# Grouped-query cross-attention with rotary embedding, then a routed sign-weight feed-forward layer

A Trainium2 kernel in raw Bass, and a series of changes to it. Each change is traced through the code, then its result is given.

The work is cut into slots, and each engine's `slot` function interleaves its part of the projections of one head group, the attention of the previous group and, in some slots, one feed-forward tile. The tensor engine transposes and multiplies into PSUM banks, the Scalar and Vector engines evacuate results as high and low float32r parts, GPSIMD does the low parts of the weights, the fills and the gathers, and the Sync engine issues most of the loads. In a slot, attention runs over `PAIRS` pairs; `probs`, `smax`, `ssum` and `srec` have two slots each, chosen by `p % 2`. A feed-forward tile passes through one PSUM bank, `b.bank`, in the steps transpose, logits, route, input scales, output scales and product. All order between engines, and much of it within one engine, comes from explicit semaphores whose counts are mostly computed from the slot number `s.U`, the pair `p` or the tile `f`.

## The inputs

The reference program's inputs, by name, type and shape:

~~~text
x: float32 [32, 64, 512]
ctx_4096: float32 [32, 64, 512]
pos_BxS2: int32 [32, 64]
mask_BxSxS2_ik0: int32 [32, 64, 64]
L0_xattn_Wq: float32 [512, 4096]
L0_xattn_Wk: float32 [512, 1024]
L0_xattn_Wv: float32 [512, 1024]
L0_xattn_Wo: float32 [4096, 512]
L0_ffn_weight: float32 [512, 512]
L0_ffn_bias: float32 [512]
L0_ffn_gate_w: float32 [8, 512]
L0_ffn_in_channel_scale: float32 [8, 512]
L0_ffn_out_channel_scale: float32 [8, 512]
~~~

## The kernel

This version passes the check below. Parts that the changes do not touch are left out, as marked.

~~~python
import concourse.bass as bass
from concourse import mybir
from contextlib import ExitStack
F32 = mybir.dt.float32
F32R = mybir.dt.float32r
I32 = mybir.dt.int32
ALU = mybir.AluOpType
ACT = mybir.ActivationFunctionType
AX = mybir.AxisListType
def attention_ffn(nc, x, ctx_in, pos, mask, wq, wk, wv, wo, ffn_w, ffn_bias, gate_w, in_scale, out_scale,
                  rope, out):
    B, S, E = x.shape
    D = 128
    H, KVH = wq.shape[1] // D, wk.shape[1] // D
    HG = H // KVH
    NE = gate_w.shape[0]
    MAXPOS = rope.shape[0]
    P = 128
    EC = E // P
    QT = 4
    TILES = B * S // P
    PAIRS = TILES // QT
    BT = PAIRS * P
    SLOTS = QT * KVH
    KQ = 1 + HG
    PROJ = KQ + 1
    CH = PROJ + HG
    RING = 5
    WRING = 3
    TJ = 2
    SCALE = float(D) ** -0.5
    MASKED = -1.0e9 / SCALE
    EPS = 1e-5
    STREAM = [0, 1, 2, 3, 6, 4, 7, 5, 8, 9]
    PLACE = [STREAM.index(c) for c in range(CH)]
# ... lines 36 to 44 left out
    with stack:
        def sb(name, shape, dt=F32):
            return stack.enter_context(nc.sbuf_tensor(name, shape, dt))
        def sem(name):
            return stack.enter_context(nc.semaphore(name))
# ... lines 50 to 56 left out
        qT = sb("qT", [P, HG // 2, 2 * BT])
        kT = sb("kT", [P, BT])
        vT = sb("vT", [P, BT])
        v_hi, v_lo = (sb(n, [P, PAIRS, D], F32R) for n in ("v_hi", "v_lo"))
        oT_hi, oT_lo = (sb(n, [P, PAIRS, HG, P], F32R) for n in ("oT_hi", "oT_lo"))
        scores = sb("scores", [P, PAIRS, 2 * P])
        msk = sb("msk", [P, PAIRS, P], I32)
        probs = sb("probs", [P, 2, 2, 2, S])
        pT_hi, pT_lo = (sb(n, [P, 2, 2 * P], F32R) for n in ("pT_hi", "pT_lo"))
        swp = sb("swp", [P, 2, BT])
        rot = sb("rot", [P, BT])
        ident = sb("ident", [P, P])
        smax = sb("smax", [P, 2, 4])
        ssum = sb("ssum", [P, 2, 4])
        srec = sb("srec", [P, 2, 4])
        c_tile, x_tile, f_tile, fT = (sb(n, [P, E]) for n in ("c_tile", "x_tile", "f_tile", "fT"))
        rows = sb("rows", [P, 2 * P])
        pos_i = sb("pos_i", [P, TILES], I32)
        pos_f, pos_w = sb("pos_f", [P, TILES]), sb("pos_w", [P, TILES])
        pos_one, pos_first = sb("pos_one", [P, 1], I32), sb("pos_first", [P, PAIRS], I32)
        s_stat, s_mv = sb("s_stat", [P, PAIRS, 6]), sb("s_mv", [P, PAIRS, 2])
        s_var, s_rstd = sb("s_var", [P, PAIRS]), sb("s_rstd", [P, PAIRS])
        half = sb("half", [P, PAIRS])
        x_stat, f_stat = sb("x_stat", [P, 6]), sb("f_stat", [P, 6])
        x_mv, f_mv = sb("x_mv", [P, 2]), sb("f_mv", [P, 2])
# ... lines 82 to 95 left out
        chunk = [stack.enter_context(nc.psum_tensor(f"chunk{i}", [P, 512], F32)) for i in range(3)]
        sc_ps, tr_ps, aux = (stack.enter_context(nc.psum_tensor(n, [P, 512], F32)) for n in ("sc_ps", "tr_ps", "aux"))
        o_ps = [stack.enter_context(nc.psum_tensor(f"o_ps{i}", [P, 512], F32)) for i in range(2)]
        C_BANK, X_BANK = [aux, sc_ps, tr_ps, o_ps[0]], [chunk[0], chunk[2], o_ps[1], aux]
        ROWS_BANK, SGN_BANK, GATE_BANK = [sc_ps, tr_ps], [sc_ps, tr_ps, o_ps[0], aux], o_ps[1]
        x_first = [x_tile, f_tile, fT, y]
        class FfnBuffers:
            def __init__(self, stat, mv, var, rstd, bank, tile, tile_T, route, routeT, rexp, rmax, rsum, rrec, xs_hi, xs_lo, y):
                self.stat, self.mv, self.var, self.rstd = stat, mv, var, rstd
                self.bank, self.tile, self.tile_T = bank, tile, tile_T
# ... lines 106 to 117 left out
        OUT_BANK = [0, 1, 2, 0]
        PROJ_BANK = [1, 2, 0, 1, 2, 1]
# ... lines 120 to 144 left out
        LAST_STEPS = 8
        block = stack.enter_context(nc.Block())
        class Slot:
            def __init__(self, q, g, ffn, intake, residual=False):
                self.q, self.g = q, g
                self.U = q * KVH + g
                n = self.U if isinstance(self.U, int) else None
                self.number = n
                self.proj = n is None or n < SLOTS
                self.attn = n is None or 1 <= n <= SLOTS
                self.wo = n is None or n >= 2
                self.first_attn, self.first_proj = n == 1, n == 0
                self.after_last = n == SLOTS + 1
                self.ffn, self.intake, self.residual = ffn, intake, residual
                self.side = side = q % 2
                self.wo_side = side if not isinstance(g, int) or g >= 2 else 1 - side
                self.new_mask = isinstance(g, int) and g == 0 and (n is None or 0 < n < SLOTS)
        def last_tile(p):
            return TILES - PAIRS + p, PAIRS + p, at_end[p]
        def run_slots(eng, slot, last_step):
            quarter(eng, slot, 0, False, True)
            with eng.Fori(1, QT - 1) as q:
                quarter(eng, slot, q, True, True)
            quarter(eng, slot, QT - 1, True, False)
            slot(Slot(QT, 0, False, False))
            last_slot = Slot(QT, 1, False, False)
            for turn in range(PAIRS + LAST_STEPS - 1):
# ... lines 172 to 182 left out
        def tile_in(s, i):
            return (s.q + 1) * PAIRS + i, (1 - s.side) * PAIRS + i
        def jobs_of(s):
            i = s.g - TJ
            t = tile_in(s, i if s.residual else s.g if isinstance(s.g, int) else s.g - PAIRS) if s.intake else None
            f = ((s.q - 1) * PAIRS + i, (1 - s.side) * PAIRS + i) if s.ffn else None
            return t, f, tile_in(s, i) if s.residual else None
        def one(tile):
            return slice(tile, tile + 1) if isinstance(tile, int) else bass.ds(tile, 1)
        def span(start, n):
            return slice(start, start + n) if isinstance(start, int) else bass.ds(start, n)
        def row(buffer, tile):
            return buffer[:, one(tile), :].rearrange("p a n -> p (a n)")
        def row_of(dram, t):
            return dram[bass.ds(t, 1)].rearrange("a p n -> (a p) n")
        def by_chunk(bank):
            return bank[:, :].rearrange("p (c n) -> p c n", n=P)
        def flat(ap):
            return ap.rearrange("p c n -> p (c n)")
        def flat2(buffer):
            return buffer[:, :, :].rearrange("p b n -> p (b n)")
        def wait_alone(eng, semaphore, count):
            eng.wait_ge(semaphore, count)
            eng.sem_inc(waits_passed, 1)
        @block.sync
        def _(sp):
            def load_tile(t):
                sp.wait_ge(c_tr, t)
                sp.dma_start(c_tile[:, :], row_of(ctx_t, t)).then_inc(c_in, 16)
                sp.wait_ge(x_tr, t)
                sp.dma_start(x_tile[:, :], row_of(x_t, t)).then_inc(x_in, 16)
            def load_weights(s):
                for n in range(CH):
# ... lines 216 to 229 left out
                    else:
                        sp.dma_start(raw[:, r, :], wo[bass.ts(grp * HG + (c - PROJ), D), :]).then_inc(raw_in[r], 16)
            def load_mask(q):
                for h in range(2):
                    sp.dma_start(msk[h * S:(h + 1) * S, :, :].rearrange("s n (b t) -> s n b t", b=2),
                                 mask_t[bass.ds(q * PAIRS, PAIRS)].rearrange("n s b t -> s n b t")).then_inc(mask_in, 16)
            def load_constants():
                load_mask(0)
                sp.dma_start(fw, ffn_w.rearrange("(c p) n -> p c n", p=P)).then_inc(fw_in, 16)
                sp.wait_ge(zeros_ok, 4)
                sp.dma_start(gate_raw[0:NE, :], gate_w).then_inc(gate_in, 16)
                for k in range(3):
                    sp.dma_start(in_raw[32 * k:32 * k + NE, :], in_scale).then_inc(sc_in, 16)
                    sp.dma_start(out_raw[32 * k:32 * k + NE, :], out_scale).then_inc(sc_in, 16)
                sp.dma_start(bias_b[:, :], ffn_bias.rearrange("(a n) -> a n", a=1).to_broadcast([P, E])).then_inc(bias_in, 16)
            def slot(s):
                if s.number == 1:
# ... lines 247 to 254 left out
                if s.number == SLOTS:
                    for h in range(HG):
                        n = s.U * CH + h
                        sp.wait_ge(wsplit_lo, n - RING + 1)
                        sp.dma_start(raw[:, n % RING, :], wo[bass.ts((KVH - 1) * HG + h, D), :]).then_inc(raw_in[n % RING], 16)
            sp.dma_start(pos_i[:, :], pos.rearrange("(n b) s -> (b s) n", b=2),
                         allow_slow_non_contiguous=True).then_inc(pos_in, 16)
            for p in range(PAIRS):
                sp.dma_start(c_first[:, p, :], row_of(ctx_t, p)).then_inc(c_first_in[p], 16)
            run_slots(sp, slot, lambda s, step, p: None)
        @block.gpsimd
        def _(pool):
            def gather_rows(dst, positions):
                return nc.gpsimd.indirect_dma_start(dst, None, rope, bass.IndirectOffsetOnAxis(ap=positions, axis=0))
            nc.gpsimd.memset(ident[:, :], 0.0).then_inc(ident_ok, 1)
            pool.wait_ge(ident_ok, 1)
            nc.gpsimd.affine_select(out=ident[:, :], in_=ident[:, :], compare_op=ALU.not_equal, fill=1.0,
                                    base=0, pattern=[[-1, P]], channel_multiplier=1).then_inc(ident_ok, 1)
            nc.gpsimd.memset(half[:, :], -0.5).then_inc(consts, 1)
            wait_alone(pool, pos_first_ok, 1)
            for p in range(PAIRS):
                gather_rows(rows_first[:, p, :], pos_first[:, p:p + 1]).then_inc(rows_first_in, 16)
            for zeros in (gate_raw[:, :], in_raw[:, :], out_raw, route[:, :],
                          pT_hi[:, :, :].bitcast(F32), pT_lo[:, :, :].bitcast(F32)):
                nc.gpsimd.memset(zeros, 0.0).then_inc(zeros_ok, 1)
            pool.wait_ge(consts, 1)
            pool.wait_ge(x_st3, PAIRS)
            nc.gpsimd.tensor_tensor(s_rstd[:, :], s_var[:, :], half[:, :], ALU.pow).then_inc(x_st4, PAIRS)
            def split_lo(s, n):
                c = STREAM[n] if s.proj else PROJ + n
                pool.wait_ge(wsplit_hi, s.U * CH + n + 1)
                if c < PROJ:
                    hi, lo = flat(w_hi[:, c % WRING, :, :]), flat(w_lo[:, c % WRING, :, :])
                else:
                    hi, lo = wo_hi[:, c - PROJ, :], wo_lo[:, c - PROJ, :]
                nc.gpsimd.tensor_tensor(lo, raw[:, n % RING, :], hi.bitcast(F32), ALU.subtract).then_inc(wsplit_lo, 1)
            def gather(t):
                wait_alone(pool, pos_ok, t + 1)
                gather_rows(rows[:, :], pos_one[:, :]).then_inc(rows_in, 16)
            def x_root(t):
                pool.wait_ge(x_st3, t + 1)
                nc.gpsimd.tensor_tensor(x_rstd[:, :], x_var[:, :], half[:, 0:1], ALU.pow).then_inc(x_st4, 1)
            def f_root(f, b):
                pool.wait_ge(f_st3, f + 1)
                nc.gpsimd.tensor_tensor(b.rstd, b.var, half[:, 0:1], ALU.pow).then_inc(f_st4, 1)
            def add_bias(f, place):
                pool.wait_ge(fn_ok, f + 1)
                nc.gpsimd.tensor_tensor(row(acc, place), row(acc, place), bias_b[:, :], ALU.add).then_inc(biased, 1)
            def xs_lo_split(f, b):
                pool.wait_ge(xs_h, f + 1)
                nc.gpsimd.tensor_tensor(b.xs_lo, b.tile_T, b.xs_hi.bitcast(F32), ALU.subtract).then_inc(xs_l, 1)
            def add_residual(f, place, b):
                wait_alone(pool, y_mul, f + 1)
                nc.gpsimd.tensor_tensor(b.y, b.y, row(acc, place), ALU.add).then_inc(y_ok, 1)
            def slot(s):
                t, f, residual = jobs_of(s)
# ... lines 311 to 323 left out
                if s.first_proj:
                    wait_alone(pool, rows_tr, PAIRS)
                    nc.gpsimd.memset(scores[:, :, :], MASKED).then_inc(fill_ok, 1)
                if s.ffn:
                    xs_lo_split(f[0], in_slot)
                if s.proj:
                    for n in range(7, CH):
                        split_lo(s, n)
                if s.ffn:
                    add_residual(*f, in_slot)
                if s.number == 1:
                    pool.wait_ge(bias_in, 16)
                if s.new_mask:
                    wait_alone(pool, shifted, s.U * PAIRS)
                    nc.gpsimd.memset(scores[:, :, :], MASKED).then_inc(fill_ok, 1)
                if s.number == SLOTS:
                    for n in range(HG):
                        split_lo(s, n)
            def last_step(s, step, p):
                f, place, b = last_tile(p)
                if step == 0 and p == 0:
                    wait_alone(pool, roped, SLOTS * KQ)
                    nc.gpsimd.memset(swp[:, 0, :], 0.0).then_inc(route_ok, 1)
                if step == 0:
                    f_root(f, b)
                if step == 1:
# ... lines 350 to 356 left out
        def _(act):
            def copy(dst, src):
                return nc.scalar.activation(dst, src, ACT.Copy)
            def split_hi(s, n):
                c = STREAM[n] if s.proj else PROJ + n
                r = n % RING
                act.wait_ge(raw_in[r], 16 * ((CH // RING) * s.U + n // RING + 1))
                if c < PROJ:
                    if not (s.first_proj and c < WRING):
                        act.wait_ge(proj_done, s.U * PROJ + c - WRING + 1)
                    hi = flat(w_hi[:, c % WRING, :, :])
                else:
                    if s.wo:
                        act.wait_ge(outproj_done, (s.U - 1) * PAIRS)
                    hi = wo_hi[:, c - PROJ, :]
                copy(hi, raw[:, r, :]).then_inc(wsplit_hi, 1)
            def v_in_rows(s):
                act.wait_ge(v_tr, s.U)
                if not s.first_attn:
                    act.wait_ge(pv_done, (s.U - 1) * PAIRS)
                copy(flat2(v_hi), tr_ps[:, :]).then_inc(v_h, 1)
            def exp_pair(s, p):
                act.wait_ge(shifted, (s.U - 1) * PAIRS + p + 1)
                e = probs[:, p % 2, :, :, :].rearrange("p a b t -> p (a b t)")
                nc.scalar.activation(e, e, ACT.Exp, scale=SCALE).then_inc(exped, 1)
            def pT_hi_split(s, p):
                n = (s.U - 1) * PAIRS + p
                act.wait_ge(probs_tr, n + 1)
                if not (s.first_attn and p == 0):
                    act.wait_ge(pv_done, n)
                copy(pT_hi[0:S, 0, :], tr_ps[0:S, 0:2 * P])
                copy(pT_hi[S:P, 1, :], tr_ps[S:P, 0:2 * P]).then_inc(pT_h, 1)
            def out_hi(s, p):
                act.wait_ge(pv_done, (s.U - 1) * PAIRS + p + 1)
                if not s.first_attn:
                    act.wait_ge(outproj_done, (s.U - 2) * PAIRS + p + 1)
                copy(oT_hi[:, p, :, :].rearrange("p h (b s) -> p b h s", b=2),
                     o_ps[p % 2][:, :].rearrange("p (b h s) -> p b h s", b=2, h=HG)).then_inc(o_hi, 1)
            def swap(s, j):
                bank = chunk[PROJ_BANK[j]]
                act.wait_ge(proj_done, s.U * PROJ + j + 1)
                if j >= 2:
                    act.wait_ge(roped, s.U * KQ + j - 1)
                elif not s.first_proj:
                    act.wait_ge(roped, s.U * KQ - j)
                b = swp[:, j % 2, :]
                copy(b[0:D // 2, :], bank[D // 2:D, :])
                copy(b[D // 2:D, :], bank[0:D // 2, :]).then_inc(swapped, 1)
# ... lines 405 to 411 left out
            def c_split(t, place):
                act.wait_ge(c_tr, t + 1)
                copy(cT_hi[:, :, span(place * P, P)], by_chunk(aux)).then_inc(c_hi, 1)
            def rope_tables(t, place):
                act.wait_ge(rows_tr, t + 1)
                copy(cosT[:, span(place * P, P)], aux[:, 0:P])
                copy(sinT[:, span(place * P, P)], aux[:, P:2 * P]).then_inc(rope_ok, 1)
            def x_split(t, place):
                act.wait_ge(x_tr, t + 1)
                copy(xT_hi[:, :, span(place * P, P)], by_chunk(aux)).then_inc(x_hi, 1)
            def f_transposed(f, b):
                act.wait_ge(fn_tr, f + 1)
                copy(b.tile_T, b.bank).then_inc(fn_T, 1)
            def router_exp(f, b):
                act.wait_ge(rm_ok, f + 1)
                nc.scalar.activation(b.rexp, b.bank[:, 0:NE], ACT.Exp, bias=b.rmax, accum_out=b.rsum).then_inc(re_ok, 1)
            def route_hi(f, b):
                act.wait_ge(rt_tr, f + 1)
                copy(b.routeT, b.bank[:, 0:P]).then_inc(rt_hi, 1)
            def xs_split(f, b):
                act.wait_ge(xs_ok, f + 1)
                copy(b.xs_hi, b.tile_T).then_inc(xs_h, 1)
            def out_scales(f, b):
                act.wait_ge(osc_done, f + 1)
                if b is in_slot:
                    act.wait_ge(out_done, 16 * (f + 1))
                copy(b.y, b.bank).then_inc(osc_ok, 1)
            def store(f, b):
                act.wait_ge(y_ok, f + 1)
                nc.scalar.dma_start(row_of(out_t, f), b.y).then_inc(out_done, 16)
            def load_residual(t, place):
                nc.scalar.dma_start(row(acc, place), row_of(x_t, t)).then_inc(res_in, 16)
            def slot(s):
# ... lines 445 to 475 left out
                if s.number == SLOTS:
                    for n in range(HG):
                        split_hi(s, n)
                if s.attn:
                    pT_hi_split(s, 2)
                if s.proj:
                    swap(s, 0)
                if s.attn:
                    out_hi(s, 1)
                if s.proj:
                    split_hi(s, 3)
                    split_hi(s, 4)
                if s.ffn:
                    route_hi(f[0], in_slot)
                if s.attn:
                    pT_hi_split(s, 3)
                if s.proj:
                    swap(s, 1)
                if s.attn:
                    out_hi(s, 2)
                if s.proj:
                    split_hi(s, 5)
                    split_hi(s, 6)
                    swap(s, 2)
                if s.attn:
                    out_hi(s, 3)
                if s.proj:
                    split_hi(s, 7)
                if s.first_proj:
                    ffn_constants()
                if s.ffn:
# ... lines 507 to 519 left out
            def last_step(s, step, p):
                f, _, b = last_tile(p)
                piece = [None, f_transposed, router_exp, route_hi, xs_split, out_scales, None, store][step]
                if piece:
                    piece(f, b)
            def ffn_constants():
                act.wait_ge(gate_tr, 1)
                copy(gateT[:, :, :], by_chunk(GATE_BANK)[:, :, 0:NE]).then_inc(gate_ok, 1)
                act.wait_ge(sc_in, 16 * 6)
                copy(in_sc[:, :], in_raw[:, :]).then_inc(sc_hi, 1)
                copy(out_sc[:, :], out_raw).then_inc(sc_hi, 1)
                for c in range(EC):
                    act.wait_ge(fw_tr, c + 1)
                    copy(sgnT[:, c, :], SGN_BANK[c][:, :]).then_inc(fw_ok, 1)
            def first_quarter():
                for p in range(PAIRS):
                    act.wait_ge(c_tr, p + 1)
                    copy(cT_hi[:, :, bass.ts(p, P)], by_chunk(C_BANK[p])).then_inc(c_hi, 1)
                split_hi(first_slot, 0)
                for p in range(PAIRS):
                    act.wait_ge(x_tr, p + 1)
                    copy(xT_hi[:, :, bass.ts(p, P)], by_chunk(X_BANK[p])).then_inc(x_hi, 1)
                split_hi(first_slot, 1)
                for i in range(PAIRS // 2):
                    act.wait_ge(rows_tr, 2 * i + 2)
                    copy(cosT[:, bass.ts(i, 2 * P)], ROWS_BANK[i][:, 0:2 * P])
                    copy(sinT[:, bass.ts(i, 2 * P)], ROWS_BANK[i][:, 2 * P:4 * P]).then_inc(rope_ok, 2)
            for p in range(PAIRS):
                nc.scalar.dma_start(acc[:, p, :], row_of(x_t, p)).then_inc(x_first_in[p], 16)
# ... lines 549 to 554 left out
        def _(dve):
            def lo_of(dst, src, hi):
                return nc.vector.tensor_tensor(dst, src, hi.bitcast(F32), ALU.subtract)
            def add_out(s, p):
                dve.wait_ge(outproj_done, (s.U - 2) * PAIRS + p + 1)
                a = row(acc, s.wo_side * PAIRS + p)
                nc.vector.tensor_tensor(a, chunk[OUT_BANK[p]][:, :], a, ALU.add).then_inc(added, 1)
            def soft_a(s, p):
                n = (s.U - 1) * PAIRS + p
                if p == 0 and isinstance(s.g, int) and s.g == 1:
                    dve.wait_ge(mask_in, 32 * (s.q + 1))
                    dve.wait_ge(fill_ok, s.q + 1)
                wait_alone(dve, scores_done, n + 1)
                nc.vector.copy_predicated(
                    scores[:, p, :].rearrange("p (a n) -> p a n", a=2),
                    msk[:, p, :].unsqueeze(1).to_broadcast([P, 2, P]),
                    sc_ps[:, 0:2 * P].rearrange("p (a n) -> p a n", a=2)).then_inc(masked, 1)
                dve.wait_ge(masked, n + 1)
                mx = smax[:, p % 2, :]
                sc = scores[:, p, :].rearrange("p (a t) -> p a t", t=S)
                nc.vector.tensor_reduce(mx, sc, AX.X, ALU.max).then_inc(maxed, 1)
                dve.wait_ge(maxed, n + 1)
                if not (s.first_attn and p < 2):
                    dve.wait_ge(probs_tr, n - 1)
                nc.vector.tensor_tensor(probs[:, p % 2, :, :, :].rearrange("p a b t -> p (a b) t"), sc,
                                        mx.unsqueeze(2).to_broadcast([P, 4, S]), ALU.subtract).then_inc(shifted, 1)
            def soft_b(s, p):
                n = (s.U - 1) * PAIRS + p
                e = probs[:, p % 2, :, :, :].rearrange("p a b t -> p (a b) t")
                dve.wait_ge(exped, n + 1)
                nc.vector.tensor_reduce(ssum[:, p % 2, :], e, AX.X, ALU.add).then_inc(summed, 1)
                dve.wait_ge(summed, n + 1)
                nc.vector.reciprocal(srec[:, p % 2, :], ssum[:, p % 2, :]).then_inc(recd, 1)
                dve.wait_ge(recd, n + 1)
                nc.vector.tensor_tensor(e, e, srec[:, p % 2, :].unsqueeze(2).to_broadcast([P, 4, S]),
                                        ALU.mult).then_inc(probs_ok, 1)
            def v_lo_split(s):
                dve.wait_ge(v_h, s.U)
                lo_of(flat2(v_lo), tr_ps[:, :], flat2(v_hi)).then_inc(v_ok, 1)
            def pT_lo_split(s, p):
                dve.wait_ge(pT_h, (s.U - 1) * PAIRS + p + 1)
                lo_of(pT_lo[0:S, 0, :], tr_ps[0:S, 0:2 * P], pT_hi[0:S, 0, :])
                lo_of(pT_lo[S:P, 1, :], tr_ps[S:P, 0:2 * P], pT_hi[S:P, 1, :]).then_inc(pT_l, 1)
            def out_lo(s, p):
                dve.wait_ge(o_hi, (s.U - 1) * PAIRS + p + 1)
                lo_of(oT_lo[:, p, :, :].rearrange("p h (b s) -> p b h s", b=2),
                      o_ps[p % 2][:, :].rearrange("p (b h s) -> p b h s", b=2, h=HG),
                      oT_hi[:, p, :, :].rearrange("p h (b s) -> p b h s", b=2)).then_inc(o_lo, 1)
            def rotate(s, j):
                n = s.U * KQ + j
                k = j % 2
                here = span(s.side * BT, BT)
                if s.first_proj and j == 0:
                    dve.wait_ge(fw_sgn, EC)
                else:
                    dve.wait_ge(roped, n)
                dve.wait_ge(swapped, n + 1)
                nc.vector.tensor_tensor(rot[:, :], chunk[PROJ_BANK[j]][:, :], cosT[:, here], ALU.mult).then_inc(cos_done, 1)
                nc.vector.tensor_tensor(swp[:, k, :], swp[:, k, :], sinT[:, here], ALU.mult).then_inc(sin_done, 1)
                if s.attn and j == 0:
                    dve.wait_ge(scores_done, s.U * PAIRS)
                dve.wait_ge(cos_done, n + 1)
                dve.wait_ge(sin_done, n + 1)
                if j == 0:
                    dst, a, b = kT[:, :], rot[:, :], swp[:, k, :]
                else:
                    h = j - 1
                    dst = qT[:, h // 2, :].rearrange("p (b a s) -> p b a s", a=2, s=S)[:, :, h % 2, :]
                    a = rot[:, :].rearrange("p (b s) -> p b s", s=S)
                    b = swp[:, k, :].rearrange("p (b s) -> p b s", s=S)
                nc.vector.tensor_tensor(dst, a, b, ALU.add).then_inc(roped, 1)
            def pick_positions(t):
                dve.wait_ge(rows_tr, t)
                nc.vector.tensor_scalar(pos_one[:, :], pos_f[:, one(t)], 0.0, float(MAXPOS - 1), ALU.max, ALU.min).then_inc(pos_ok, 1)
            def tile_stats(src, stat, mv, var, st1, st2, st3, n):
                nc.vector.bn_stats(stat, src).then_inc(st1, 1)
                wait_alone(dve, st1, n + 1)
                nc.vector.bn_aggr(mv, stat).then_inc(st2, 1)
                dve.wait_ge(st2, n + 1)
                nc.vector.tensor_scalar(var, mv[:, 1:2], EPS, None, ALU.add).then_inc(st3, 1)
            def x_stats(t):
                dve.wait_ge(x_in, 16 * (t - PAIRS + 1))
                tile_stats(x_tile[:, :], x_stat[:, :], x_mv[:, :], x_var[:, :], x_st1, x_st2, x_st3, t)
            def x_norm(t):
                dve.wait_ge(x_st4, t + 1)
                nc.vector.tensor_scalar(x_tile[:, :], x_tile[:, :], x_mv[:, 0:1], x_rstd[:, :],
                                        ALU.subtract, ALU.mult).then_inc(xn_ok, 1)
            def c_lo_split(t, place):
                dve.wait_ge(c_hi, t + 1)
                lo_of(cT_lo[:, :, span(place * P, P)], by_chunk(aux), cT_hi[:, :, span(place * P, P)]).then_inc(c_lo, 1)
            def x_lo_split(t, place):
                dve.wait_ge(x_hi, t + 1)
                lo_of(xT_lo[:, :, span(place * P, P)], by_chunk(aux), xT_hi[:, :, span(place * P, P)]).then_inc(x_lo, 1)
            def f_stats(f, place, b):
                tile_stats(row(acc, place), b.stat, b.mv, b.var, f_st1, f_st2, f_st3, f)
            def f_norm(f, place, b):
                dve.wait_ge(f_st4, f + 1)
                nc.vector.tensor_scalar(b.tile, row(acc, place), b.mv[:, 0:1], b.rstd,
                                        ALU.subtract, ALU.mult).then_inc(fn_ok, 1)
            def router_max(f, b):
                dve.wait_ge(lg_done, f + 1)
                nc.vector.tensor_reduce(b.rmax, b.bank[:, 0:NE], AX.X, ALU.max, negate=True).then_inc(rm_ok, 1)
            def routing(f, b):
                dve.wait_ge(re_ok, f + 1)
                nc.vector.reciprocal(b.rrec, b.rsum).then_inc(rr_ok, 1)
                dve.wait_ge(rr_ok, f + 1)
                nc.vector.tensor_scalar(b.route[:, 0:96].rearrange("p (a n) -> p a n", n=32)[:, :, 0:NE],
                                        b.rexp.unsqueeze(1).to_broadcast([P, 3, NE]), b.rrec, None,
                                        ALU.mult).then_inc(rt_ok, 1)
            def route_lo(f, b):
                dve.wait_ge(rt_hi, f + 1)
                lo_of(b.routeT[64:96, :], b.bank[64:96, 0:P], b.routeT[64:96, :]).then_inc(rt_lo, 1)
            def scale_in(f, b):
                dve.wait_ge(isc_done, f + 1)
                nc.vector.tensor_tensor(b.tile_T, b.bank, b.tile_T, ALU.mult).then_inc(xs_ok, 1)
            def finish(f, b):
                dve.wait_ge(f_done, f + 1)
                dve.wait_ge(osc_ok, f + 1)
                nc.vector.tensor_tensor(b.y, b.bank, b.y, ALU.mult).then_inc(y_mul, 1)
            def slot(s):
                t, f, residual = jobs_of(s)
# ... lines 676 to 714 left out
                    soft_b(s, 3)
                if s.ffn:
                    routing(f[0], in_slot)
                if s.attn:
                    out_lo(s, 0)
                    pT_lo_split(s, 2)
                if s.first_proj:
                    ffn_constants()
                if s.proj:
                    rotate(s, 0)
                if s.attn:
                    out_lo(s, 1)
                if s.ffn:
                    route_lo(f[0], in_slot)
                if s.attn:
                    pT_lo_split(s, 3)
                if s.proj:
                    rotate(s, 1)
                if s.attn:
                    out_lo(s, 2)
                if s.ffn:
                    scale_in(f[0], in_slot)
                if s.proj:
                    rotate(s, 2)
                if s.first_proj:
                    scales_lo()
                if s.attn:
                    out_lo(s, 3)
                if s.proj:
                    rotate(s, 3)
                if s.ffn:
# ... lines 746 to 768 left out
            def first_positions():
                dve.wait_ge(pos_in, 16)
                nc.vector.tensor_copy(pos_f[:, :], pos_i[:, :]).then_inc(pos1, 1)
                dve.wait_ge(pos1, 1)
                nc.vector.tensor_scalar(pos_w[:, :], pos_f[:, :], 0.0, float(MAXPOS), ALU.is_lt, ALU.mult).then_inc(pos2, 1)
                dve.wait_ge(pos2, 1)
                nc.vector.tensor_tensor(pos_f[:, :], pos_f[:, :], pos_w[:, :], ALU.add).then_inc(pos1, 1)
                dve.wait_ge(pos1, 2)
                nc.vector.tensor_scalar(pos_first[:, :], pos_f[:, 0:PAIRS], 0.0, float(MAXPOS - 1),
                                        ALU.max, ALU.min).then_inc(pos_first_ok, 1)
                dve.sem_inc(pos_ok, PAIRS)
            def first_quarter():
                for p in range(PAIRS):
# ... lines 782 to 784 left out
                    here = bass.ts(p, P)
                    lo_of(cT_lo[:, :, here], by_chunk(C_BANK[p]), cT_hi[:, :, here]).then_inc(c_lo, 1)
                for p in range(PAIRS):
                    dve.wait_ge(x_st1, p + 1)
                    nc.vector.bn_aggr(s_mv[:, p, :], s_stat[:, p, :]).then_inc(x_st2, 1)
                dve.wait_ge(x_st2, PAIRS)
                nc.vector.tensor_scalar(s_var[:, :].unsqueeze(2), s_mv[:, :, 1:2], EPS, None, ALU.add).then_inc(x_st3, PAIRS)
                dve.wait_ge(x_st4, PAIRS)
                for p in range(PAIRS):
                    nc.vector.tensor_scalar(x_first[p][:, :], acc[:, p, :], s_mv[:, p, 0:1], s_rstd[:, p:p + 1],
                                            ALU.subtract, ALU.mult).then_inc(xn_ok, 1)
                for p in range(PAIRS):
                    dve.wait_ge(x_hi, p + 1)
                    here = bass.ts(p, P)
                    lo_of(xT_lo[:, :, here], by_chunk(X_BANK[p]), xT_hi[:, :, here]).then_inc(x_lo, 1)
            def ffn_constants():
                dve.wait_ge(fw_in, 16)
                for c in range(EC):
                    if c > 0:
                        dve.wait_ge(fw_sgn, c)
                    nc.vector.tensor_scalar(rot[:, :], fw[:, c, :], 0.0, None, ALU.is_lt).then_inc(fw_neg, 1)
                    dve.wait_ge(fw_neg, c + 1)
                    nc.vector.scalar_tensor_tensor(fw[:, c, :], fw[:, c, :], 0.0, rot[:, :],
                                                   ALU.is_gt, ALU.subtract).then_inc(fw_sgn, 1)
            def scales_lo():
                dve.wait_ge(sc_hi, 2)
                lo_of(in_sc[32:64, :], in_raw[32:64, :], in_sc[32:64, :]).then_inc(sc_lo, 1)
                lo_of(out_sc[32:64, :], out_raw[32:64, :], out_sc[32:64, :]).then_inc(sc_lo, 1)
# ... lines 813 to 816 left out
        def _(pe):
            def transpose(dst, src):
                return nc.tensor.transpose(dst, src, ident[:, :])
            def transpose_tile(bank, src):
                for c in range(EC):
                    last = transpose(bank[:, bass.ts(c, P)], src[:, bass.ts(c, P)])
                return last
# ... lines 824 to 866 left out
            def probs_T(s, p):
                n = (s.U - 1) * PAIRS + p
                pe.wait_ge(probs_ok, n + 1)
                if p == 0:
                    pe.wait_ge(v_ok, s.U)
                else:
                    pe.wait_ge(pT_l, n)
                for hp in range(2):
                    last = transpose(tr_ps[:, bass.ts(hp, P)], probs[:, p % 2, hp, :, :].rearrange("p b t -> p (b t)"))
                last.then_inc(probs_tr, 1)
            def values(s, p):
                n = (s.U - 1) * PAIRS + p
                pe.wait_ge(pT_l, n + 1)
                if not (s.first_attn and p < 2):
                    pe.wait_ge(o_lo, n - 1)
                split_products(o_ps[p % 2][:, :], [(v_hi[:, p, :], v_lo[:, p, :], flat2(pT_hi), flat2(pT_lo))]).then_inc(pv_done, 1)
            def project(s, j):
                if s.first_proj and j < 2:
                    pe.wait_ge(c_lo if j == 0 else x_lo, PAIRS)
                if j < 3 and s.wo:
                    pe.wait_ge(added, (s.U - 2) * PAIRS + 2 + j)
                elif j == 0 and not s.first_proj:
                    pe.wait_ge(vT_ok, s.U)
                elif j == 1 and not s.first_proj:
                    pe.wait_ge(cos_done, s.U * KQ)
                elif j == 2 and not s.first_proj:
                    pe.wait_ge(cos_done, (s.U - 1) * KQ + 3)
                elif j >= 3:
                    pe.wait_ge(cos_done, s.U * KQ + [1, 2, 4][j - 3])
                pe.wait_ge(wsplit_lo, s.U * CH + PLACE[j] + 1)
                src_hi, src_lo = (xT_hi, xT_lo) if 0 < j < PROJ - 1 else (cT_hi, cT_lo)
                here = span(s.side * BT, BT)
                split_products(chunk[PROJ_BANK[j]][:, :],
                               [(w_hi[:, j % WRING, c, :], w_lo[:, j % WRING, c, :], src_hi[:, c, here], src_lo[:, c, here])
                                for c in range(EC)]).then_inc(proj_done, 1)
            def t_context(t):
                pe.wait_ge(c_in, 16 * (t - PAIRS + 1))
                transpose_tile(aux, c_tile).then_inc(c_tr, 1)
            def t_rows(t):
                pe.wait_ge(c_lo, t + 1)
                pe.wait_ge(rows_in, 16 * (t - PAIRS + 1))
                transpose(aux[:, 0:P], rows[:, 0:P])
                transpose(aux[:, P:2 * P], rows[:, P:2 * P]).then_inc(rows_tr, 1)
            def t_x(t):
                pe.wait_ge(rope_ok, t + 1)
                pe.wait_ge(xn_ok, t + 1)
                transpose_tile(aux, x_tile).then_inc(x_tr, 1)
            def t_f(f, b):
                pe.wait_ge(fn_ok, f + 1)
                transpose_tile(b.bank, b.tile).then_inc(fn_tr, 1)
            def t_logits(f, b):
                pe.wait_ge(fn_T, f + 1)
                for c in range(EC):
                    last = nc.tensor.matmul(b.bank[:, 0:NE], b.tile_T[:, bass.ts(c, P)], gateT[:, c, :],
                                            start=c == 0, stop=c == EC - 1)
                last.then_inc(lg_done, 1)
            def t_route(f, b):
                pe.wait_ge(rt_ok, f + 1)
                transpose(b.bank[:, 0:P], b.route).then_inc(rt_tr, 1)
            def t_in_scales(f, b):
                pe.wait_ge(rt_lo, f + 1)
                for c in range(EC):
                    last = nc.tensor.matmul(b.bank[:, bass.ts(c, P)], in_sc[:, bass.ts(c, P)], b.routeT,
                                            start=True, stop=True)
                last.then_inc(isc_done, 1)
            def t_out_scales(f, b):
                pe.wait_ge(xs_ok, f + 1)
                nc.tensor.matmul(b.bank, b.routeT, out_sc[:, :], start=True, stop=True).then_inc(osc_done, 1)
            def t_product(f, b):
                pe.wait_ge(osc_ok, f + 1)
                pe.wait_ge(xs_l, f + 1)
                for c in range(EC):
                    nc.tensor.matmul(b.bank, b.xs_hi[:, bass.ts(c, P)], sgnT[:, c, :], start=c == 0, stop=False)
                    last = nc.tensor.matmul(b.bank, b.xs_lo[:, bass.ts(c, P)], sgnT[:, c, :],
                                            start=False, stop=c == EC - 1)
                last.then_inc(f_done, 1)
            def slot(s):
                if s.number == 1:
# ... lines 945 to 973 left out
                    scores_of(s, 3)
                    probs_T(s, 1)
                    values(s, 0)
                if s.ffn:
                    t_logits(f, in_slot)
                if s.proj:
                    project(s, 0)
                if s.attn:
                    probs_T(s, 2)
                    values(s, 1)
                if s.proj:
                    project(s, 1)
                if s.ffn:
                    t_route(f, in_slot)
                if s.attn:
                    probs_T(s, 3)
                    values(s, 2)
                if s.proj:
                    project(s, 2)
                if s.first_proj:
                    ffn_constants()
                if s.ffn:
                    t_in_scales(f, in_slot)
                if s.attn:
                    values(s, 3)
                if s.proj:
                    project(s, 3)
                if s.ffn:
                    t_out_scales(f, in_slot)
                if s.proj:
# ... lines 1004 to 1014 left out
            def first_quarter():
# ... lines 1016 to 1025 left out
                for p in range(PAIRS):
# ... lines 1027 to 1029 left out
                    transpose(bank[:, bass.ts(i, P)], rows_first[:, p, 0:P])
                    transpose(bank[:, bass.ts(2 + i, P)], rows_first[:, p, P:2 * P]).then_inc(rows_tr, 1)
            def ffn_constants():
                pe.wait_ge(x_lo, PAIRS)
                pe.wait_ge(rope_ok, PAIRS)
                pe.wait_ge(gate_in, 16)
                transpose_tile(GATE_BANK, gate_raw).then_inc(gate_tr, 1)
                pe.wait_ge(fw_sgn, EC)
                for c in range(EC):
                    for o in range(EC):
                        last = transpose(SGN_BANK[c][:, bass.ts(o, P)], fw[:, o, bass.ts(c, P)])
                    last.then_inc(fw_tr, 1)
            first_quarter()
            run_slots(pe, slot, last_step)
_INS = ["x", "ctx_4096", "pos_BxS2", "mask_BxSxS2_ik0", "L0_xattn_Wq", "L0_xattn_Wk", "L0_xattn_Wv", "L0_xattn_Wo",
        "L0_ffn_weight", "L0_ffn_bias", "L0_ffn_gate_w", "L0_ffn_in_channel_scale", "L0_ffn_out_channel_scale"]
def rope_table(positions=512, dim=128, theta=10000.0):
    import numpy as np
    inv = (1.0 / np.float32(theta) ** (np.arange(0, dim, 2, dtype=np.float32) / np.float32(dim))).astype(np.float32)
    angle = np.arange(positions, dtype=np.float32)[:, None] * inv[None, :]
    c, s = np.cos(angle), np.sin(angle)
    return np.concatenate([c, c, -s, s], axis=1).astype(np.float32)
def kernel(**inputs):
# ... lines 1053 to 1058 left out
    args = [nc.dram_tensor(n, a.shape, mybir.dt.from_np(a.dtype), kind="ExternalInput").ap() for n, a in arrays.items()]
    shape = arrays["in_x"].shape
    args.append(nc.dram_tensor("result", shape, F32, kind="ExternalOutput").ap())
# ... lines 1062 to 1065 left out
~~~

## The check

Each version is built for the chip and then run in the instruction-level simulator with its race detector on. The run must end, and the outputs must be finite and agree with the reference within bounds. A version can fail by a data race (a PSUM bank conflict among them), a semaphore race, a deadlock, NaN or inf, wrong values, a read of memory that it has not written, or a refusal by the build. The simulator fills memory that was never written with NaN and refuses most reads of bytes that still belong to an earlier tile.

## Change 1, to the kernel above

~~~diff
--- before.py
+++ after.py
@@ -154,9 +154,11 @@
                 self.attn = n is None or 1 <= n <= SLOTS
                 self.wo = n is None or n >= 2
                 self.first_attn, self.first_proj = n == 1, n == 0
+                self.first_wo = n == 2
                 self.after_last = n == SLOTS + 1
                 self.ffn, self.intake, self.residual = ffn, intake, residual
-                self.side = side = q % 2
+                side = q % 2
+                self.side = side
                 self.wo_side = side if not isinstance(g, int) or g >= 2 else 1 - side
                 self.new_mask = isinstance(g, int) and g == 0 and (n is None or 0 < n < SLOTS)
         def last_tile(p):
@@ -274,8 +276,7 @@
             wait_alone(pool, pos_first_ok, 1)
             for p in range(PAIRS):
                 gather_rows(rows_first[:, p, :], pos_first[:, p:p + 1]).then_inc(rows_first_in, 16)
-            for zeros in (gate_raw[:, :], in_raw[:, :], out_raw, route[:, :],
-                          pT_hi[:, :, :].bitcast(F32), pT_lo[:, :, :].bitcast(F32)):
+            for zeros in (gate_raw[:, :], in_raw[:, :], out_raw, route[:, :], pT_hi[:, :, :].bitcast(F32), pT_lo[:, :, :].bitcast(F32)):
                 nc.gpsimd.memset(zeros, 0.0).then_inc(zeros_ok, 1)
             pool.wait_ge(consts, 1)
             pool.wait_ge(x_st3, PAIRS)
@@ -485,12 +486,12 @@
                 if s.proj:
                     split_hi(s, 3)
                     split_hi(s, 4)
+                if s.attn:
+                    pT_hi_split(s, 3)
+                if s.proj:
+                    swap(s, 1)
                 if s.ffn:
                     route_hi(f[0], in_slot)
-                if s.attn:
-                    pT_hi_split(s, 3)
-                if s.proj:
-                    swap(s, 1)
                 if s.attn:
                     out_hi(s, 2)
                 if s.proj:
@@ -590,7 +591,8 @@
                                         ALU.mult).then_inc(probs_ok, 1)
             def v_lo_split(s):
                 dve.wait_ge(v_h, s.U)
-                lo_of(flat2(v_lo), tr_ps[:, :], flat2(v_hi)).then_inc(v_ok, 1)
+                lo_of(flat2(v_lo), tr_ps[:, :],
+                      flat2(v_hi)).then_inc(v_ok, 1)
             def pT_lo_split(s, p):
                 dve.wait_ge(pT_h, (s.U - 1) * PAIRS + p + 1)
                 lo_of(pT_lo[0:S, 0, :], tr_ps[0:S, 0:2 * P], pT_hi[0:S, 0, :])
@@ -724,12 +726,11 @@
                     rotate(s, 0)
                 if s.attn:
                     out_lo(s, 1)
+                    pT_lo_split(s, 3)
+                if s.proj:
+                    rotate(s, 1)
                 if s.ffn:
                     route_lo(f[0], in_slot)
-                if s.attn:
-                    pT_lo_split(s, 3)
-                if s.proj:
-                    rotate(s, 1)
                 if s.attn:
                     out_lo(s, 2)
                 if s.ffn:
@@ -983,11 +984,11 @@
                     values(s, 1)
                 if s.proj:
                     project(s, 1)
-                if s.ffn:
-                    t_route(f, in_slot)
                 if s.attn:
                     probs_T(s, 3)
                     values(s, 2)
+                if s.ffn:
+                    t_route(f, in_slot)
                 if s.proj:
                     project(s, 2)
                 if s.first_proj:
~~~

The change moves the in-slot calls of `t_route`, `route_hi` and `route_lo` behind `values(s, 2)`, `swap(s, 1)` and `rotate(s, 1)`, adds an attribute `first_wo`, and re-lays out some lines. Two things are to be checked: whether the waits on `rt_ok`, `rt_tr`, `rt_hi` and `rt_lo` can all be met in the new engine orders, and whether `in_slot`'s bank keeps the transposed route until `route_lo` has read it.

On PE, `t_route` now follows `probs_T(s, 3)` and `values(s, 2)`. These wait for `soft_b(s, 3)`, `pT_lo_split(s, 2)` and `out_lo(s, 0)`, all ahead of `route_lo` on the Vector engine, as is `routing`, which raises `rt_ok`. On the Scalar engine, `pT_hi_split(s, 3)` and `swap(s, 1)` need `probs_T(s, 3)`, `values(s, 2)` and `project(s, 1)`, all ahead of `t_route`, and a `roped` count of the previous slot. On the Vector engine, `pT_lo_split(s, 3)` and `rotate(s, 1)` need `pT_h` and `swapped`, raised ahead of `route_hi`. No call that was overtaken needs a moved call, so all four waits are met.

`t_route` waits for `rt_ok`, which follows `re_ok`, so the logits have been read. `route_hi` waits for `rt_tr`, `route_lo` for `rt_hi`, and the bank's next writer, `t_in_scales`, for `rt_lo` at `f + 1`. Each rises once per tile. Between `t_route` and `t_in_scales`, in a slot with a feed-forward tile, PE now has only `project(s, 2)`, which writes `chunk[0]` and already stood there. The route stays until it has been read.

Verdict: it passes the check.

Result: the version passed the check.

## Change 2, on top of change 1

~~~diff
--- before.py
+++ after.py
@@ -66,7 +66,7 @@
         swp = sb("swp", [P, 2, BT])
         rot = sb("rot", [P, BT])
         ident = sb("ident", [P, P])
-        smax = sb("smax", [P, 2, 4])
+        smax, sbias = sb("smax", [P, 2, 4]), sb("sbias", [P, 2, 4])
         ssum = sb("ssum", [P, 2, 4])
         srec = sb("srec", [P, 2, 4])
         c_tile, x_tile, f_tile, fT = (sb(n, [P, E]) for n in ("c_tile", "x_tile", "f_tile", "fT"))
@@ -335,7 +335,7 @@
                 if s.number == 1:
                     pool.wait_ge(bias_in, 16)
                 if s.new_mask:
-                    wait_alone(pool, shifted, s.U * PAIRS)
+                    wait_alone(pool, exped, s.U * PAIRS)
                     nc.gpsimd.memset(scores[:, :, :], MASKED).then_inc(fill_ok, 1)
                 if s.number == SLOTS:
                     for n in range(HG):
@@ -377,9 +377,15 @@
                     act.wait_ge(pv_done, (s.U - 1) * PAIRS)
                 copy(flat2(v_hi), tr_ps[:, :]).then_inc(v_h, 1)
             def exp_pair(s, p):
-                act.wait_ge(shifted, (s.U - 1) * PAIRS + p + 1)
-                e = probs[:, p % 2, :, :, :].rearrange("p a b t -> p (a b t)")
-                nc.scalar.activation(e, e, ACT.Exp, scale=SCALE).then_inc(exped, 1)
+                n = (s.U - 1) * PAIRS + p
+                if not (s.first_attn and p < 2):
+                    act.wait_ge(probs_tr, n - 1)
+                act.wait_ge(shifted, n + 1)
+                e = probs[:, p % 2, :, :, :].rearrange("p a b t -> p (a b) t")
+                for k in range(4):
+                    last = nc.scalar.activation(e[:, k, :], scores[:, p, bass.ts(k, S)], ACT.Exp, scale=SCALE,
+                                                bias=sbias[:, p % 2, k:k + 1], accum_out=ssum[:, p % 2, k:k + 1])
+                last.then_inc(exped, 1)
             def pT_hi_split(s, p):
                 n = (s.U - 1) * PAIRS + p
                 act.wait_ge(probs_tr, n + 1)
@@ -486,12 +492,12 @@
                 if s.proj:
                     split_hi(s, 3)
                     split_hi(s, 4)
+                if s.ffn:
+                    route_hi(f[0], in_slot)
                 if s.attn:
                     pT_hi_split(s, 3)
                 if s.proj:
                     swap(s, 1)
-                if s.ffn:
-                    route_hi(f[0], in_slot)
                 if s.attn:
                     out_hi(s, 2)
                 if s.proj:
@@ -571,20 +577,14 @@
                     msk[:, p, :].unsqueeze(1).to_broadcast([P, 2, P]),
                     sc_ps[:, 0:2 * P].rearrange("p (a n) -> p a n", a=2)).then_inc(masked, 1)
                 dve.wait_ge(masked, n + 1)
-                mx = smax[:, p % 2, :]
-                sc = scores[:, p, :].rearrange("p (a t) -> p a t", t=S)
-                nc.vector.tensor_reduce(mx, sc, AX.X, ALU.max).then_inc(maxed, 1)
+                nc.vector.tensor_reduce(smax[:, p % 2, :], scores[:, p, :].rearrange("p (a t) -> p a t", t=S),
+                                        AX.X, ALU.max, negate=True).then_inc(maxed, 1)
                 dve.wait_ge(maxed, n + 1)
-                if not (s.first_attn and p < 2):
-                    dve.wait_ge(probs_tr, n - 1)
-                nc.vector.tensor_tensor(probs[:, p % 2, :, :, :].rearrange("p a b t -> p (a b) t"), sc,
-                                        mx.unsqueeze(2).to_broadcast([P, 4, S]), ALU.subtract).then_inc(shifted, 1)
+                nc.vector.tensor_scalar(sbias[:, p % 2, :], smax[:, p % 2, :], SCALE, None, ALU.mult).then_inc(shifted, 1)
             def soft_b(s, p):
                 n = (s.U - 1) * PAIRS + p
                 e = probs[:, p % 2, :, :, :].rearrange("p a b t -> p (a b) t")
                 dve.wait_ge(exped, n + 1)
-                nc.vector.tensor_reduce(ssum[:, p % 2, :], e, AX.X, ALU.add).then_inc(summed, 1)
-                dve.wait_ge(summed, n + 1)
                 nc.vector.reciprocal(srec[:, p % 2, :], ssum[:, p % 2, :]).then_inc(recd, 1)
                 dve.wait_ge(recd, n + 1)
                 nc.vector.tensor_tensor(e, e, srec[:, p % 2, :].unsqueeze(2).to_broadcast([P, 4, S]),
@@ -726,11 +726,12 @@
                     rotate(s, 0)
                 if s.attn:
                     out_lo(s, 1)
+                if s.ffn:
+                    route_lo(f[0], in_slot)
+                if s.attn:
                     pT_lo_split(s, 3)
                 if s.proj:
                     rotate(s, 1)
-                if s.ffn:
-                    route_lo(f[0], in_slot)
                 if s.attn:
                     out_lo(s, 2)
                 if s.ffn:
@@ -984,11 +985,11 @@
                     values(s, 1)
                 if s.proj:
                     project(s, 1)
+                if s.ffn:
+                    t_route(f, in_slot)
                 if s.attn:
                     probs_T(s, 3)
                     values(s, 2)
-                if s.ffn:
-                    t_route(f, in_slot)
                 if s.proj:
                     project(s, 2)
                 if s.first_proj:
~~~

The change has `exp_pair` read `scores` with bias `sbias` and sum into `ssum`, drops the Vector engine's subtraction and sum, and moves the routing calls earlier. Two things are to be checked: whether `scores` and `sbias` are rewritten only after `exp_pair` has read them, and whether the `probs_tr` wait in `exp_pair` protects `probs` and `ssum` and can always be met.

Every `soft_b` waits for `exped` at `n + 1`, so `soft_b(s, 3)` sees all of the slot's exponentials before the next slot's `copy_predicated` touches `scores`. The memset waits for `exped` at `s.U * PAIRS`, the same count, and nothing in `exp_pair` needs GPSIMD's later work. Pair `n` reuses the `sbias` slot of pair `n - 2`. In the version it starts from, `soft_a` for `n` waited for `probs_tr` at `n - 1`, which needs `soft_b` of `n - 2`; that call therefore stands ahead on the same queue, and its `exped` wait covers the old read.

`probs_tr` reaches `n - 1` in `probs_T` of pair `n - 2`, after `probs_ok`, which follows the reciprocal of `ssum`. Both buffers are free then. The Scalar engine already depended on that count through `shifted`, so the wait can be met. The bias is `SCALE` times the negated maximum, and four `accum_out` columns are complete at `exped`. `t_route` waits only for `rt_ok`, and the three routing calls return to the order of the kernel above, which passes, so they also proceed.

Verdict: it passes the check.

Result: the version passed the check.

## Change 3, to the kernel above

~~~diff
--- before.py
+++ after.py
@@ -485,8 +485,6 @@
                 if s.proj:
                     split_hi(s, 3)
                     split_hi(s, 4)
-                if s.ffn:
-                    route_hi(f[0], in_slot)
                 if s.attn:
                     pT_hi_split(s, 3)
                 if s.proj:
@@ -590,7 +588,8 @@
                                         ALU.mult).then_inc(probs_ok, 1)
             def v_lo_split(s):
                 dve.wait_ge(v_h, s.U)
-                lo_of(flat2(v_lo), tr_ps[:, :], flat2(v_hi)).then_inc(v_ok, 1)
+                lo_of(flat2(v_lo), tr_ps[:, :],
+                      flat2(v_hi)).then_inc(v_ok, 1)
             def pT_lo_split(s, p):
                 dve.wait_ge(pT_h, (s.U - 1) * PAIRS + p + 1)
                 lo_of(pT_lo[0:S, 0, :], tr_ps[0:S, 0:2 * P], pT_hi[0:S, 0, :])
@@ -730,6 +729,8 @@
                     pT_lo_split(s, 3)
                 if s.proj:
                     rotate(s, 1)
+                if s.ffn:
+                    route_lo(f[0], in_slot)
                 if s.attn:
                     out_lo(s, 2)
                 if s.ffn:
@@ -988,6 +989,8 @@
                 if s.attn:
                     probs_T(s, 3)
                     values(s, 2)
+                if s.ffn:
+                    t_route(f, in_slot)
                 if s.proj:
                     project(s, 2)
                 if s.first_proj:
~~~

The change takes the in-slot `route_hi` call out of the Scalar engine's order and adds a `route_lo` call after `rotate(s, 1)` and a `t_route` call after `values(s, 2)`. Two things are to be checked: whether `rt_hi` reaches the count that each `route_lo` waits for, and whether `rt_tr` and `rt_lo` still advance by one per tile, as their waiters count.

`route_lo` begins with `dve.wait_ge(rt_hi, f + 1)`, and `rt_hi` rises in `route_hi`. For the first in-slot tile `f` is 0, so the count must be 1. With the in-slot call gone, the Scalar engine has its next `route_hi` in `last_step`, behind the slots of all quarters. The first `route_lo`, which stands ahead of `pT_lo_split(s, 3)`, finds 0 and holds the Vector engine.

`t_route` and `route_lo` are now called twice per tile, so `rt_tr` and `rt_lo` would rise by two and let later tiles through early. This second fault does not show: `rt_lo` is still 0, and PE's two transposes into the bank are in its own order with no reader issued.

PE cannot pass `t_in_scales`, which waits for `rt_lo` at 1. `values(s, 3)` stands behind it, so `pv_done` stays one short of `s.U * PAIRS`. The Scalar engine's `out_hi(s, 3)` waits for exactly that count, and `last_step` is behind `out_hi(s, 3)`. Vector waits for Scalar, Scalar for PE, PE for Vector.

Verdict: it deadlocks.

Result: the version deadlocked.

~~~text
DeadlockException: Deadlock detected!
simulate(): machine quiescent with 17 timeline(s) still parked — deadlock:
  Core 0: ACT waits for PE, PE waits for DVE, DVE waits for ACT.
  The program has branches, so an instruction said to be still to come may never run.
  Core 0: ACT is stuck at I-2658 (RegisterAlu, just before kernel.py:359): pv_done (Sem164) is 39 and must be >= 40. PE I-6925 (Matmult, kernel.py:830) adds 1 on each pass of its loop, and PE is stuck in that loop at I-7605; 35 more instructions would add to it.
~~~

## Change 4, on top of change 2

~~~diff
--- before.py
+++ after.py
@@ -577,10 +577,14 @@
                     msk[:, p, :].unsqueeze(1).to_broadcast([P, 2, P]),
                     sc_ps[:, 0:2 * P].rearrange("p (a n) -> p a n", a=2)).then_inc(masked, 1)
                 dve.wait_ge(masked, n + 1)
-                nc.vector.tensor_reduce(smax[:, p % 2, :], scores[:, p, :].rearrange("p (a t) -> p a t", t=S),
-                                        AX.X, ALU.max, negate=True).then_inc(maxed, 1)
+                mx = smax[:, p % 2, :]
+                sc = scores[:, p, :].rearrange("p (a t) -> p a t", t=S)
+                nc.vector.tensor_reduce(mx, sc, AX.X, ALU.max).then_inc(maxed, 1)
                 dve.wait_ge(maxed, n + 1)
-                nc.vector.tensor_scalar(sbias[:, p % 2, :], smax[:, p % 2, :], SCALE, None, ALU.mult).then_inc(shifted, 1)
+                if not (s.first_attn and p < 2):
+                    dve.wait_ge(probs_tr, n - 1)
+                nc.vector.tensor_tensor(probs[:, p % 2, :, :, :].rearrange("p a b t -> p (a b) t"), sc,
+                                        mx.unsqueeze(2).to_broadcast([P, 4, S]), ALU.subtract).then_inc(shifted, 1)
             def soft_b(s, p):
                 n = (s.U - 1) * PAIRS + p
                 e = probs[:, p % 2, :, :, :].rearrange("p a b t -> p (a b) t")
~~~

The change has `soft_a` take the maximum without negation and write the shifted scores into `probs` under a `probs_tr` wait, in place of computing `sbias`. Two things are to be checked: whether `sbias[:, p % 2, :]` holds the scaled negated maximum when `exp_pair` reads it, and whether the writes of `probs` by `soft_a` and `exp_pair` are ordered and leave the right values.

In the version it starts from, `soft_a` ends by writing `SCALE` times the negated maximum into `sbias[:, p % 2, :]` and raising `shifted`. Here that `tensor_scalar` is gone; `smax` receives the plain maximum, and `shifted` is raised by the subtraction into `probs`. `exp_pair` is unchanged and passes `bias=sbias[:, p % 2, k:k + 1]`. In the first attention slot with `p` 0, its `probs_tr` wait is skipped, `shifted` reaches 1, and the activation with `k` 0 takes as bias a column that has had no writer.

For `probs`, from the third pair on `soft_a` waits for `probs_tr` at `n - 1` before its subtraction, so pair `n - 2` has been transposed. `exp_pair` waits for `shifted` at `n + 1` before it writes the same slot. The two writes are ordered, but the activation reads `scores`, so the shifted values are overwritten unread and the subtraction of the maximum rests on the bias alone.

The first activation of the first pair therefore reads `sbias` memory that this version has not written.

Verdict: it reads memory that it has not written, or goes out of bounds.

Result: the version read memory that it had not written, or went out of bounds.

~~~text
RuntimeError: Attempt to read data for sbuf tensor sbias (id: 34) accessed memory that's uninitialized
~~~

## Change 5, on top of change 1

~~~diff
--- before.py
+++ after.py
@@ -276,7 +276,8 @@
             wait_alone(pool, pos_first_ok, 1)
             for p in range(PAIRS):
                 gather_rows(rows_first[:, p, :], pos_first[:, p:p + 1]).then_inc(rows_first_in, 16)
-            for zeros in (gate_raw[:, :], in_raw[:, :], out_raw, route[:, :], pT_hi[:, :, :].bitcast(F32), pT_lo[:, :, :].bitcast(F32)):
+            for zeros in (gate_raw[:, :], in_raw[:, :], out_raw, route[:, :],
+                          pT_hi[:, :, :].bitcast(F32), pT_lo[:, :, :].bitcast(F32)):
                 nc.gpsimd.memset(zeros, 0.0).then_inc(zeros_ok, 1)
             pool.wait_ge(consts, 1)
             pool.wait_ge(x_st3, PAIRS)
@@ -486,6 +487,8 @@
                 if s.proj:
                     split_hi(s, 3)
                     split_hi(s, 4)
+                if s.ffn:
+                    route_hi(f[0], in_slot)
                 if s.attn:
                     pT_hi_split(s, 3)
                 if s.proj:
~~~

The change adds an in-slot `route_hi` call before `pT_hi_split(s, 3)`, beside the one after `swap(s, 1)`, and splits a line of the memset loop. Two things are to be checked: whether `rt_hi` advances by one per tile, so that `route_lo`'s wait for `f + 1` covers its own tile, and whether `routeT` is left unwritten by `route_hi` once `route_lo` may run.

Both `route_hi` calls wait for `rt_tr` at `f + 1`, raised once by `t_route`, and each adds 1 to `rt_hi`. The count rises by two per tile. For tile 0 the first call alone gives 1, which is all that `route_lo` asks for, so `route_lo` is not held for the second call.

Both calls write the whole of `b.routeT`. Between them the Scalar engine waits, in `pT_hi_split(s, 3)` and `swap(s, 1)`, for `probs_tr`, `pv_done`, `proj_done` and a `roped` count of the previous slot. PE raised the first three ahead of `t_route`, and none depends on `rt_hi`. The second copy's own wait is already met. Apart from the queue's issue order, which says nothing of completion, nothing orders its write after the first copy's write of `routeT`: a race on that buffer.

Those two copies store equal values, but a second fault would hurt a chip: `route_lo` may write rows 64 to 95 while the second copy rewrites them. It comes later, since `rotate(s, 1)` precedes it and needs `swap(s, 1)`, directly ahead of the second copy.

Verdict: it fails with a data race.

Result: the version failed with a data race.

~~~text
RaceCondition: Single-core race (core 0)
WRITE(routeT) without proper synchronization with prior op WRITE(routeT) which is Activation instruction #437, but this WRITE is only synchronized with Activation instructions through #431.
Prior Instruction I-2622 : ACT Activation wait:S[rt_tr]>=R[Activation_tmp_2567] out=[dt.float32r@routeT_set:[[128, 128], [1, 128]]] in=[dt.float32@aux_set:[[512, 128], [1, 128]], 0, 1, 0] func=ActivationFunctionType.Copy  update:S[rt_hi]++1
Current Instruction I-2636 : ACT Activation wait:S[rt_tr]>=R[Activation_tmp_2567] out=[dt.float32r@routeT_set:[[128, 128], [1, 128]]] in=[dt.float32@aux_set:[[512, 128], [1, 128]], 0, 1, 0] func=ActivationFunctionType.Copy  update:S[rt_hi]++1
~~~

## Change 6, on top of change 2

~~~diff
--- before.py
+++ after.py
@@ -377,15 +377,9 @@
                     act.wait_ge(pv_done, (s.U - 1) * PAIRS)
                 copy(flat2(v_hi), tr_ps[:, :]).then_inc(v_h, 1)
             def exp_pair(s, p):
-                n = (s.U - 1) * PAIRS + p
-                if not (s.first_attn and p < 2):
-                    act.wait_ge(probs_tr, n - 1)
-                act.wait_ge(shifted, n + 1)
-                e = probs[:, p % 2, :, :, :].rearrange("p a b t -> p (a b) t")
-                for k in range(4):
-                    last = nc.scalar.activation(e[:, k, :], scores[:, p, bass.ts(k, S)], ACT.Exp, scale=SCALE,
-                                                bias=sbias[:, p % 2, k:k + 1], accum_out=ssum[:, p % 2, k:k + 1])
-                last.then_inc(exped, 1)
+                act.wait_ge(shifted, (s.U - 1) * PAIRS + p + 1)
+                e = probs[:, p % 2, :, :, :].rearrange("p a b t -> p (a b t)")
+                nc.scalar.activation(e, e, ACT.Exp, scale=SCALE).then_inc(exped, 1)
             def pT_hi_split(s, p):
                 n = (s.U - 1) * PAIRS + p
                 act.wait_ge(probs_tr, n + 1)
~~~

The change has `exp_pair` apply one in-place `ACT.Exp` to `probs` after the wait on `shifted`, without `scores`, `sbias`, `accum_out` or the `probs_tr` wait. Two things are to be checked: whether `probs[:, p % 2]` holds the pair's shifted scores when the activation reads it, and whether `ssum[:, p % 2, :]` holds the pair's sums when `soft_b` takes its reciprocal.

In the version it starts from, `soft_a` reduces `scores` to a negated maximum in `smax`, writes `sbias`, and raises `shifted` with that write; it stores nothing in `probs`. `exp_pair` there took its input from `scores`. Here the activation takes its input from `probs[:, p % 2]`, and `shifted` at `n + 1` says only that `sbias` is ready. The pair's shifted scores are not in the buffer, so the exponentials are wrong whatever bytes it holds. If lines that are left out have already filled the buffer, that is a fault of value, and values are compared only after the run ends.

For the sums, the starting version filled `ssum[:, p % 2, k:k + 1]` through `accum_out` in the four activations. The single activation has no `accum_out`, and `soft_b` goes straight from `dve.wait_ge(exped, n + 1)` to `nc.vector.reciprocal(srec[:, p % 2, :], ssum[:, p % 2, :])`. In the first attention slot, pair 0, `exped` reaches 1 and the reciprocal reads four columns that have had no writer. The run ends there, on a read of unwritten `ssum`.

Verdict: it reads memory that it has not written, or goes out of bounds.

Result: the version read memory that it had not written, or went out of bounds.

~~~text
RuntimeError: Attempt to read data for sbuf tensor ssum (id: 35) accessed memory that's uninitialized
~~~
